# A change to a kernel

A Trainium2 kernel in raw Bass. Each change is traced through the code before it is run; then its result is given, and at the end why.

## The inputs

From the reference program:

~~~python
kernel_name = 'mk_flamingo_gated_d1_seqx_r4_6d0349'
~~~

The reference program's inputs, by name, type and shape:

~~~text
x: float32 [4, 512, 256]
ctx_1024: float32 [4, 1024, 256]
g_xattn: float32 [1]
g_ffn: float32 [1]
L0_xattn_Wq: float32 [256, 256]
L0_xattn_bq: float32 [256]
L0_xattn_Wk: float32 [256, 256]
L0_xattn_bk: float32 [256]
L0_xattn_Wv: float32 [256, 256]
L0_xattn_bv: float32 [256]
L0_xattn_Wo: float32 [256, 256]
L0_xattn_bo: float32 [256]
L0_ffn_gate_w: float32 [256, 8]
L0_ffn_gate_b: float32 [8]
L0_ffn_sw1: float32 [1, 256, 512]
L0_ffn_sb1: float32 [1, 512]
L0_ffn_sw2: float32 [1, 256, 256]
L0_ffn_sb2: float32 [1, 256]
L0_ffn_rw1: float32 [8, 256, 512]
L0_ffn_rb1: float32 [8, 512]
L0_ffn_rw2: float32 [8, 256, 256]
L0_ffn_rb2: float32 [8, 256]
~~~

## The kernel

This version passes the check below. Parts that the changes do not touch are left out, as marked.

~~~python
import math
from contextlib import ExitStack
import concourse.bass as bass
from concourse import mybir
F32 = mybir.dt.float32
F32R = mybir.dt.float32r
BF16 = mybir.dt.bfloat16
ALU = mybir.AluOpType
ACT = mybir.ActivationFunctionType
X_AXIS = mybir.AxisListType.X
P = 128
NB, NQ, NK, D = 4, 512, 1024, 256
NH, DH = 16, 16
DT = D // P
QT = NQ // P
KT = NK // P
HG = 4
NG = NH // HG
UNITS = NB * NG
TERMS = ((0, 0), (0, 1), (1, 0), (1, 1), (0, 2), (2, 0))
SROWS = len(TERMS) * DH
MROWS = SROWS + 3
VW = 32
NE = 9
NR = NE - 1
FF = 256
EARLY = 3
WCOLS = DT * 2 * FF + DT * D
BLK = 512
EPS = 1e-5
SCALE = 1.0 / DH ** 0.5
def build(nc, x, ctx_in, gates, wqkv, bqkv, wo, bo, gate_w, gate_b, wexp, b1, b2, ident, tri, out):
    dram = lambda name, shape, dt: nc.dram_tensor(name, shape, dt, kind="Internal").ap()
# ... lines 34 to 38 left out
    with ExitStack() as es:
        sb = lambda name, shape, dt=F32, st=es: st.enter_context(nc.sbuf_tensor(name, shape, dt))
        ps = lambda name, shape, st=es: st.enter_context(nc.psum_tensor(name, shape, F32))
        sem = lambda name: es.enter_context(nc.semaphore(name))
        xs = sb("xs", [P, NB * QT, D])
        idn = sb("idn", [P, P])
        eW1H = sb("eW1H", [P, EARLY, DT, 2 * FF], F32R)
        eW1L = sb("eW1L", [P, EARLY, DT, 2 * FF], F32R)
        eW2H = sb("eW2H", [P, EARLY, DT, D], F32R)
        eW2L = sb("eW2L", [P, EARLY, DT, D], F32R)
        wraw = sb("wraw", [P, 2, WCOLS])
        trimask = sb("trimask", [P, NR, NR])
        tg_in = sb("tg_in", [P, 2])
        tg = sb("tg", [P, 2])
        bq_s = sb("bq_s", [P, 3, DT])
        gb_s = sb("gb_s", [NR, 1])
        gw_raw = sb("gw_raw", [P, DT, NR])
        gwH = sb("gwH", [P, DT, NR], F32R)
        gwL = sb("gwL", [P, DT, NR], F32R)
        blank = sb("blank", [P, 1])
        none = sb("none", [HG * QT, 1])
        stats = sb("stats", [P, QT, 6])
        mv = sb("mv", [P, QT, 2])
        veps = sb("veps", [P, QT])
        std = sb("std", [P, QT])
        rstd = sb("rstd", [P, QT])
        nt = sb("nt", [P, QT])
        sa = ExitStack()
        a_names = [("parts", [P, 3, DT, 3, BLK], BF16), ("vst", [P, 4, 2, NH, VW], F32), ("kf", [P, 2, BLK], F32),
                   ("wA_raw", [P, 3, DT, D], F32), ("ctxt", [P, 2, QT, D], F32), ("zA", [P, QT, D], F32),
                   ("wAH", [P, 3, DT, D], F32R), ("wAL", [P, 3, DT, D], F32R), ("tH", [P, 3, DT, BLK], F32R),
                   ("tL", [P, 3, DT, BLK], F32R)]
        parts, vst, kf, wA_raw, ctxt, zA, wAH, wAL, tH, tL = (sb(*a, sa) for a in a_names)
        sa.close()
        nbytes = lambda shape, dt: (2 if dt == BF16 else 4) * math.prod(shape[1:])
        z_names = [("zTH", [P, 2, DT, BLK], F32R), ("zTL", [P, 2, DT, BLK], F32R), ("a_in", [P, QT, D], F32),
                   ("aT", [P, DT, BLK], F32), ("wo_s", [P, DT, D], F32), ("bo_s", [P, D], F32),
                   ("z2", [P, QT, D], F32), ("pt", [P, 4, QT, NR], F32), ("small", [P, 3, QT], F32),
                   ("cmp", [P, 2, QT * NR, NR], F32), ("rank", [P, QT * NR], F32), ("cwT", [NE, 2, BLK], F32),
                   ("b1_s", [P, NE, 4], F32), ("b2_s", [NE, D], F32)]
        zTH, zTL, a_in, aT, wo_s, bo_s, z2, pt, small, cmp, rank, cwT, b1_s, b2_s = (sb(*a) for a in z_names)
        lT = cmp[0:NR].rearrange("e a r n -> e (a r n)")
        sB = ExitStack()
        b_names = [("pr", [P, 4, HG, NQ], F32), ("vt", [P, NG, KT, HG * VW], F32), ("osb", [P, NQ], F32),
                   ("rden", [P, QT * HG], F32), ("ast", [P, 2, QT, HG * DH], F32)]
        pr, vt, osb, rden, ast = (sb(*b, sB) for b in b_names)
        over = sum(nbytes(a, t) for _, a, t in a_names) - sum(nbytes(a, t) for _, a, t in z_names + b_names)
        if over > -64:
            sb("gap", [P, over // 4 + 32], F32, sB)
        mneg = sb("mneg", [P, 2, HG * QT], F32, sB)
# ... lines 89 to 96 left out
        lW2L = sb("lW2L", [P, NE - EARLY, DT, D], F32R)
        cwb = sb("cwb", [P, 2, BLK])
        sil = sb("sil", [P, 2, BLK])
        g = sb("g", [P, 2, BLK])
        gH = sb("gH", [P, 2, 2, BLK], F32R)
        gL = sb("gL", [P, 2, 2, BLK], F32R)
        yT = aT
        o_s = z2
        pa = ExitStack()
        psT = ps("psT", [P, DT, BLK], pa)
        psF = ps("psF", [P, DT, BLK], pa)
        psV = ps("psV", [P, 2, 2, D], pa)
        pa.close()
# ... lines 110 to 113 left out
        pb.close()
        psX = ps("psX", [P, 2, BLK])
        psH = ps("psH", [P, 2, 2, BLK])
        psY = ps("psY", [P, 2, BLK])
        psE = psO[:].rearrange("p a t -> p (a t)")
        consts = sem("consts"); idn_in = sem("idn_in")
        wkv_in = sem("wkv_in"); wq_in = sem("wq_in")
        x0_in = sem("x0_in"); x_in = sem("x_in")
        ctx_ld = [sem("ctx_in0"), sem("ctx_in1")]
        c_in = sem("c_in"); v_ld = [sem(f"unit_v_in{s}") for s in range(NG)]
        wA_hi = sem("wA_hi"); wA_ok = sem("wA_ok")
        gw_ok = sem("gw_ok")
        dchain = sem("dve_chain")
        tanh_ok = sem("tanh_ok")
        var_ok = sem("var_ok"); std_ok = sem("std_ok"); z_ok = sem("z_ok")
        t_full = sem("t_full"); t_hi = sem("t_hi"); t_split = sem("t_split")
        f_full = sem("f_full"); f_taken = sem("f_taken"); r_ok = sem("r_ok"); k_ok = sem("k_parts_ok")
        v_full = sem("v_full"); v_taken = sem("v_taken")
        qk_st = [sem(f"parts_stored{c}") for c in range(3)]
        v_st = [sem(f"v_stored{s}") for s in range(4)]
        pads = sem("pads"); ones_k = sem("ones_k"); cw_ones = sem("cw_ones")
        unit_ld = [sem(f"unit_in{s}") for s in range(NG)]
        m_ld = [sem(f"max_in{s}") for s in range(NG)]
        m_full = sem("m_full"); m_free = sem("m_free")
        mt_full = sem("mt_full"); mt_copied = sem("mt_copied"); mt_split = sem("mt_split"); m_chain = sem("m_chain"); none_ok = sem("none_ok")
        s_full = sem("s_full"); e_done = sem("exp_done")
        pv_done = sem("pv_done")
        o_copied = sem("o_copied"); ot_full = sem("ot_full"); o_taken = sem("o_taken")
# ... lines 142 to 155 left out
        def w1(e, part):
            return (eW1H, eW1L)[part][:, e] if e < EARLY else (lW1H, lW1L)[part][:, e - EARLY]
        def w2(e, part):
            return (eW2H, eW2L)[part][:, e] if e < EARLY else (lW2H, lW2L)[part][:, e - EARLY]
        def cw_of(b):
            return cwT[:, bass.ds(b % 2, 1)].rearrange("e a t -> e (a t)")
        TILES = HG * QT
        FIRST = 12
        REST = TILES - FIRST
        AHEAD = TILES + FIRST
        MAX_TURN = 2
        MAX_COPY = 3
        LEAD = 2
        EARLY_PLACES = [(NB - 2, 1, place) for place in ("v1", "v3", "f0", "f1")]
        EARLY_PLACES += [(NB - 2, 2, place) for place in ("f0", "f1")]
        EARLY_PLACES += [(NB - 1, c, place) for c in range(2) for place in ("v1", "v2", "v3", "f0", "f1")]
        def early_tiles(b, c, place):
            if not isinstance(b, int):
                return []
            return [i for i, where in enumerate(EARLY_PLACES) if where == (b, c, place)]
        def max_tiles(u, step):
            for j in (2 * step, 2 * step + 1):
                yield (j, 1, FIRST + j) if j < REST else (j, 2, j - REST)
        def exists(last, u):
            return not last or u < NG
        block = es.enter_context(nc.Block())
        @block.sync
        def _(sp):
            sp.dma_start(ctxt[:, 0], ctx_in[0, 0:BLK].rearrange("(t p) d -> p t d", p=P)).then_inc(ctx_ld[0], 16)
            sp.dma_start(idn[:], ident).then_inc(idn_in, 16)
            sp.dma_start(wA_raw[:, 1:3], wqkv[:, 1:3]).then_inc(wkv_in, 16)
            sp.dma_start(ctxt[:, 1], ctx_in[0, BLK:2 * BLK].rearrange("(t p) d -> p t d", p=P)).then_inc(ctx_ld[1], 16)
            sp.dma_start(wA_raw[:, 0], wqkv[:, 0]).then_inc(wq_in, 16)
            sp.dma_start(xs[:, 0:QT, :], x[0].rearrange("(t p) d -> p t d", p=P)).then_inc(x0_in, 16)
            sp.dma_start(tg_in[:], gates).then_inc(consts, 16)
            sp.dma_start(bq_s[:], bqkv).then_inc(consts, 16)
            sp.dma_start(gw_raw[:], gate_w).then_inc(consts, 16)
            sp.dma_start(gb_s[:], gate_b).then_inc(consts, 16)
            sp.dma_start(trimask[:], tri).then_inc(consts, 16)
            for b in range(1, NB):
                sp.dma_start(xs[:, b * QT:(b + 1) * QT, :],
                             x[b].rearrange("(t p) d -> p t d", p=P)).then_inc(x_in, 16)
            def stores(b, load_next, before_last=None):
                if load_next:
                    for h in range(2):
                        sp.wait_ge(t_full, 6 * b + 2 * h + 2)
                        sp.dma_start(ctxt[:, h], ctx_in[b + 1, h * BLK:(h + 1) * BLK].rearrange(
                            "(t p) d -> p t d", p=P)).then_inc(ctx_ld[h], 16)
                for c in range(3):
                    if c == 2 and before_last:
                        before_last()
                    if c < 2:
                        for s in range(2):
                            slot = 2 * c + s
                            sp.wait_ge(v_taken, 2 + 4 * b + slot + 1)
                            sp.dma_start(v_pad[b, 2 * slot:2 * slot + 2].rearrange("t p c -> p t c"),
                                         vst[:, slot].rearrange("p t h v -> p t (h v)")).then_inc(v_st[slot], 16)
                    for m in range(DT):
                        sp.wait_ge(k_ok, 2 + 6 * b + 2 * c + m + 1)
                        dst = q_parts[b] if c == 2 else k_parts[b, :, :, c * BLK:(c + 1) * BLK]
                        sp.dma_start(dst[:, m * P:(m + 1) * P, :].rearrange("s p t -> p s t"),
                                     parts[:, c, m]).then_inc(qk_st[c], 16)
            def load_unit(b, u):
                for t, (qp, kp) in enumerate(TERMS):
                    rows = slice(t * DH, (t + 1) * DH)
                    heads = slice(u * HG * DH, (u + 1) * HG * DH)
                    sp.dma_start(qst[rows, u], q_parts[b, qp, heads, :].rearrange("(h d) t -> d h t", d=DH)
                                 ).then_inc(unit_ld[u], 16)
                    sp.dma_start(kst[rows, u], k_parts[b, kp, heads, :].rearrange("(h d) t -> d h t", d=DH)
                                 ).then_inc(unit_ld[u], 16)
            def load_values(b, u):
                sp.dma_start(vt[:, u], v_pad[b, :, :, u * HG * VW:(u + 1) * HG * VW].rearrange("k p c -> p k c")
                             ).then_inc(v_ld[u], 16)
            def load_max(b, u):
                for s in range(3):
                    sp.dma_start(qst[SROWS + s:SROWS + s + 1, u], msb[:, u % 2, s, :]).then_inc(m_ld[u], 16)
            def first_unit():
                for c in range(3):
                    sp.wait_ge(qk_st[c], 32 + 32)
                load_unit(0, 0)
# ... lines 236 to 240 left out
            def first_max():
                sp.wait_ge(mt_split, 1)
                load_max(0, 0)
            stores(NB - 1, False)
            first_max()
            sp.wait_ge(f_full, 6 + 6 * NB)
            for s in range(4):
                sp.wait_ge(v_st[s], 16 + 16)
# ... lines 249 to 258 left out
            def unit_dmas(b, u, last):
                if exists(last, u + 1):
                    sp.wait_ge(mt_split, 4 * b + u + 2)
                    load_max(b, (u + 1) % NG)
                if not last:
                    sp.wait_ge(pv_done, 4 + KT * (4 * b + u + 1))
                    load_unit(b + 1, u)
                    load_values(b + 1, u)
                sp.wait_ge(o_taken, 4 * b + u + 2)
                sp.dma_start(attn[b, :, :, u * HG * DH:(u + 1) * HG * DH], ast[:, u % 2]).then_inc(a_st[u % 2], 16)
# ... lines 269 to 282 left out
            def store_weights(b):
                sp.wait_ge(cwt_ok, b + 1)
                cols = bass.ds(b * BLK, BLK)
                sp.dma_start(cw_rows[:, cols], cw_of(b)[0:NR]).then_inc(cw_st, 16)
            def broadcast_weights(b, e):
                sp.wait_ge(g_ok, 2 + 18 * b + (2 * (e - 1) if e > 2 else 0))
                row = cw_rows[e - 1:e, bass.ds(b * BLK, BLK)]
                sp.dma_start(cwb[:, e % 2, :], row.to_broadcast([P, BLK])).then_inc(cwb_ld[e % 2], 16)
            def expert_dmas(b, last):
                for e in range(3, NE):
                    broadcast_weights(b, e)
                if not last:
                    sp.wait_ge(at_full, b + 2)
                    sp.dma_start(a_in[:], attn[(b + 2) % NB]).then_inc(a_ld, 16)
                    store_weights(b + 1)
                    sp.wait_ge(cw_st, 16 * (b + 2))
                    for e in (1, 2):
                        broadcast_weights(b + 1, e)
                sp.wait_ge(y_taken, b + 2)
                sp.dma_start(out[b].rearrange("(t p) d -> p t d", p=P), o_s[:]).then_inc(out_st, 16)
            sp.wait_ge(at_full, 1)
            sp.dma_start(a_in[:], attn[1]).then_inc(a_ld, 16)
            store_weights(0)
            sp.wait_ge(ot_full, UNITS)
            sp.wait_ge(cw_st, 16)
            for e in (1, 2):
                broadcast_weights(0, e)
            with sp.Fori(0, NB - 1) as b:
                expert_dmas(b, False)
            expert_dmas(NB - 1, True)
            sp.wait_ge(out_st, 16 + 16 * NB)
            sp.wait_ge(a_ld, 16 * (NB + 1))
        @block.gpsimd
        def _(pool):
            for s, n in ((f_full, 6), (t_split, 2), (f_taken, 2), (k_ok, 2), (v_taken, 2), (m_free, 2), (e_done, 2),
                         (pv_done, 4), (o_taken, 1), (g_ok, 2), (w2_done, 2), (y_taken, 1), (out_st, 16)):
                pool.sem_inc(s, n)
            for c in range(3):
                pool.sem_inc(qk_st[c], 32)
            for s in range(4):
                pool.sem_inc(v_st[s], 16)
            for s in range(2):
                pool.sem_inc(a_st[s], 16)
            nc.gpsimd.memset(none[:], 0.0).then_inc(none_ok, 1)
            pool.wait_ge(none_ok, 1)
            nc.gpsimd.memset(vst[:, :, :, :, DH:VW].rearrange("p a b h v -> p (a b h) v"), 0.0).then_inc(pool_c, 1)
            pool.wait_ge(pool_c, 1)
            nc.gpsimd.memset(vst[:, :, :, :, DH:DH + 1].rearrange("p a b h v -> p (a b h) v"), 1.0).then_inc(pads, 1)
            pool.wait_ge(pads, 1)
            nc.gpsimd.memset(kst[SROWS:MROWS], 1.0).then_inc(ones_k, 1)
            pool.wait_ge(ones_k, 1)
            def split_max(n, parity):
                pool.wait_ge(mt_copied, n + 1)
                nc.gpsimd.tensor_tensor(msb[:, parity, 0], mcp[:], none[:].to_broadcast([HG * QT, P]), ALU.subtract).then_inc(m_chain, 1)
                pool.wait_ge(m_chain, 3 * n + 1)
                nc.gpsimd.tensor_tensor(mcp[:], mcp[:], msb[:, parity, 0], ALU.subtract).then_inc(m_chain, 1)
                pool.wait_ge(m_chain, 3 * n + 2)
                nc.gpsimd.tensor_tensor(msb[:, parity, 1], mcp[:], none[:].to_broadcast([HG * QT, P]), ALU.subtract).then_inc(m_chain, 1)
                pool.wait_ge(m_chain, 3 * n + 3)
                nc.gpsimd.tensor_tensor(msb[:, parity, 2], mcp[:], msb[:, parity, 1], ALU.subtract
                                        ).then_inc(mt_split, 1)
            def third_parts(b):
                for c in range(3):
                    for m in range(DT):
                        pool.wait_ge(r_ok, 6 * b + 2 * c + m + 1)
                        nc.gpsimd.tensor_tensor(parts[:, c, m, 2], kf[:, m], parts[:, c, m, 1],
                                                ALU.subtract).then_inc(k_ok, 1)
            pool.wait_ge(z_ok, 1)
            nc.gpsimd.dma_start(wraw[:, 0], wexp[0]).then_inc(raw_ld[0], 16)
            nc.gpsimd.dma_start(wraw[:, 1], wexp[1]).then_inc(raw_ld[1], 16)
# ... lines 353 to 357 left out
            for s in range(4):
                pool.wait_ge(v_st[s], 16 + 16 * NB)
            pool.wait_ge(f_full, 6 + 6 * NB)
            nc.gpsimd.memset(cwT[:], 1.0).then_inc(cw_ones, 1)
            pool.wait_ge(cw_ones, 1)
            def prepare(e, r, outs):
                nw1 = DT * 2 * FF
                base = 1 + 3 * e
                hi1, lo1, hi2, lo2 = outs
                raw1, raw2 = wraw[:, r, 0:nw1], wraw[:, r, nw1:WCOLS]
                nc.gpsimd.tensor_copy(hi1, raw1).then_inc(pool_c, 1)
                pool.wait_ge(pool_c, base + 1)
                nc.gpsimd.tensor_tensor(lo1, raw1, hi1.bitcast(F32), ALU.subtract).then_inc(pool_c, 1)
                nc.gpsimd.tensor_copy(hi2, raw2).then_inc(pool_c, 1)
                pool.wait_ge(pool_c, base + 3)
                nc.gpsimd.tensor_tensor(lo2, raw2, hi2.bitcast(F32), ALU.subtract).then_inc(w_ok, 1)
                pool.wait_ge(w_ok, e + 1)
            def flat(tensors, e):
                return tuple(t[:, bass.ds(e, 1)].rearrange("p a k c -> p (a k c)") for t in tensors)
# ... lines 377 to 389 left out
            for s in range(2):
                pool.wait_ge(a_st[s], 16 + 16 * UNITS // 2)
            for e in range(EARLY, NE):
                r = e % 2
                pool.wait_ge(raw_ld[r], 16 * (e // 2 + 1))
                prepare(e, r, flat((lW1H, lW1L, lW2H, lW2L), e - EARLY))
                if e + 2 < NE:
                    nc.gpsimd.dma_start(wraw[:, r], wexp[e + 2]).then_inc(raw_ld[r], 16)
        @block.scalar
        def _(act):
            def sqrt_of(n):
                act.wait_ge(var_ok, n)
                nc.scalar.activation(std[:], veps[:], ACT.Sqrt).then_inc(std_ok, 1)
            def weights_high(part):
                nc.scalar.copy(wAH[:, part].rearrange("p a k c -> p (a k c)"),
                               wA_raw[:, part].rearrange("p a k c -> p (a k c)")).then_inc(wA_hi, 1)
            act.wait_ge(wkv_in, 16)
            weights_high(slice(1, 3))
            def high(b, c):
                act.wait_ge(f_full, 6 * b + 2 * c + 2)
                for k in range(DT):
                    act.wait_ge(t_full, 6 * b + 2 * c + k + 1)
                    nc.scalar.copy(tH[:, c, k], psT[:, k]).then_inc(t_hi, 1)
            def biased(b, c):
                for m in range(DT):
                    i = 6 * b + 2 * c + m
                    act.wait_ge(f_full, 6 + i + 1)
                    act.wait_ge(k_ok, i + 1)
                    act.wait_ge(qk_st[c], 32 * (b + 1))
                    bias = bq_s[:, 0 if c == 2 else 1, m:m + 1]
                    nc.scalar.activation(kf[:, m], psF[:, m], ACT.Identity, bias=bias)
                    nc.scalar.activation(parts[:, c, m, 0], psF[:, m], ACT.Identity,
                                         bias=bias).then_inc(f_taken, 1)
            def values(b, c):
                for s in range(2):
                    slot = 2 * c + s
                    act.wait_ge(v_full, 4 * b + slot + 1)
                    act.wait_ge(v_st[slot], 16 * (b + 1))
                    nc.scalar.copy(vst[:, slot, :, :, 0:DH], psV[:, s].rearrange("p t (h d) -> p t h d", d=DH)
                                   ).then_inc(v_taken, 1)
            def phase_a(b, last):
                values(b, 0)
                biased(b, 0)
                high(b, 2)
                if not last:
                    sqrt_of(b + 2)
                values(b, 1)
                biased(b, 1)
                if not last:
                    high(b + 1, 0)
                biased(b, 2)
                if not last:
                    high(b + 1, 1)
            def copy_max(n, parity):
                act.wait_ge(mt_full, n + 1)
                nc.scalar.copy(mcp[:], psO[0:TILES, parity, 0:P]).then_inc(mt_copied, 1)
            high(0, 0)
            high(0, 1)
# ... lines 448 to 458 left out
            def exponentials(s, slot, j):
                if j == 0:
                    act.wait_ge(pv_done, s + 1)
                act.wait_ge(s_full, 4 * s + j + 1)
                nc.scalar.activation(pr[:, slot, j], psS[:, j % 2], ACT.Exp, scale=SCALE).then_inc(e_done, 1)
            for s in range(LEAD):
                for j in range(HG):
                    exponentials(s, s % 4, j)
            def unit_exps(b, u, last):
                n = 4 * b + u
                for k in range(KT):
                    ahead = exists(last, u + (k + LEAD) // KT)
                    for j in range(HG):
# ... lines 472 to 476 left out
                        if k == KT - 1 and j == 1:
                            act.wait_ge(pv_done, 4 + KT * (n + 1))
                            nc.scalar.copy(osb[:], psO[:, u % 2]).then_inc(o_copied, 1)
                    if last and u == NG - 1 and k in router and k < KT - 1:
                        router[k](0)
            def r_attn(b):
                act.wait_ge(at_full, b + 1)
                for k in range(DT):
                    nc.scalar.activation(aT[:, k], psX[:, k], ACT.Identity,
                                         bias=bq_s[:, 2, k:k + 1]).then_inc(at_ok, 1)
            def r_sqrt(b):
                sqrt_of(NB + 1 + b)
            def r_high(b):
                act.wait_ge(zt_full, b + 1)
                for k in range(DT):
                    nc.scalar.copy(zTH[:, bass.ds(b % 2, 1), k].rearrange("p a c -> p (a c)"), psX[:, k]).then_inc(zt_hi, 1)
            def r_logits(b):
                act.wait_ge(lg_full, b + 1)
                nc.scalar.activation(lT[:], psX[0:NR, 0], ACT.Identity, bias=gb_s[:, 0:1]).then_inc(lg_sb, 1)
            def r_exp(b):
                act.wait_ge(d_ok, b + 1)
                nc.scalar.activation(pt[:, 1], pt[:, 0], ACT.Exp).then_inc(ex_ok, 1)
            def r_cwt(b):
                act.wait_ge(cwt_full, b + 1)
                nc.scalar.copy(cw_of(b)[0:NR], psX[0:NR, 0]).then_inc(cwt_ok, 1)
            router = {0: r_attn, 2: r_sqrt, 3: r_high, 4: r_logits, 5: r_exp, 7: r_cwt}
            with act.Fori(0, NB - 1) as b:
# ... lines 504 to 510 left out
            def silu(b, e, j):
                act.wait_ge(h_full, 18 * b + 2 * e + j + 1)
                nc.scalar.activation(sil[:, j], psH[:, j, 0], ACT.Silu, bias=b1_s[:, e, j:j + 1]).then_inc(sil_ok, 1)
            def gated_high(b, e, j):
                if j == 0:
                    act.wait_ge(w2_done, 9 * b + (e + 1 if e else 2))
                act.wait_ge(g_ok, 2 + 18 * b + 2 * e + j + 1)
                nc.scalar.copy(gH[:, e % 2, j], g[:, j]).then_inc(gh_ok, 1)
            def sum_copy(b):
                act.wait_ge(w2_done, 2 + 9 * (b + 1))
                for m in range(DT):
                    nc.scalar.copy(yT[:, m], psY[:, m]).then_inc(y_copied, 1)
            for s in range(2):
                act.wait_ge(a_st[s], 16 + 16 * UNITS // 2)
# ... lines 525 to 529 left out
            def experts(b, last):
                for e in range(1, NE):
                    for j in range(2):
                        silu(b, e, j)
                        gated_high(b, e, j)
                    if not last and e - 1 in router:
                        router[e - 1](b + 1)
                if not last:
                    silu(b + 1, 0, 0)
                sum_copy(b)
                if not last:
                    gated_high(b + 1, 0, 0)
                    silu(b + 1, 0, 1)
# ... lines 543 to 547 left out
        def _(dve):
            V = nc.vector
            def chain(ins, value):
                ins.then_inc(dchain, 1)
                dve.wait_ge(dchain, value)
            NORM1, NORM2 = 3, 7
            def variances(rows, base):
                V.memset(blank[:], 0.0)
                for t in range(QT):
                    last = V.bn_stats(stats[:, t], rows(t))
                chain(last, base + 1)
                V.memset(blank[:], 0.0)
                for t in range(QT):
                    last = V.bn_aggr(mv[:, t], stats[:, t])
                chain(last, base + 2)
                V.tensor_scalar(veps[:], mv[:, :, 1], EPS, None, ALU.add).then_inc(var_ok, 1)
            def normalise(rows, dst, done, nth, base):
                dve.wait_ge(std_ok, nth)
                chain(V.reciprocal(rstd[:], std[:]), base + 1)
                chain(V.tensor_tensor(nt[:], rstd[:], rstd[:], ALU.mult), base + 2)
                chain(V.tensor_tensor(nt[:], nt[:], veps[:], ALU.mult), base + 3)
                chain(V.tensor_scalar(nt[:], nt[:], -0.5, 1.5, ALU.mult, ALU.add), base + 4)
                chain(V.tensor_tensor(rstd[:], rstd[:], nt[:], ALU.mult), base + 5)
                for t in range(QT):
                    last = V.tensor_scalar(dst[:, t], rows(t), mv[:, t, 0:1], rstd[:, t:t + 1],
                                           ALU.subtract, ALU.mult)
                last.then_inc(done, 1)
            def x_rows(b):
                return lambda t: xs[:, bass.ds(b * QT + t, 1)].rearrange("p a d -> p (a d)")
            def low(b, c):
                for k in range(DT):
                    dve.wait_ge(t_hi, 6 * b + 2 * c + k + 1)
                    V.tensor_tensor(tL[:, c, k], psT[:, k], tH[:, c, k].bitcast(F32),
                                    ALU.subtract).then_inc(t_split, 1)
            def early_tile(i):
                dve.wait_ge(m_full, i + 1)
                V.tensor_reduce(mneg[:, 0, i:i + 1], psE, X_AXIS, ALU.max, negate=True).then_inc(m_free, 1)
            def early(b, c, place):
                for i in early_tiles(b, c, place):
                    early_tile(i)
            def second_parts(b, c, base):
                for t in range(QT):
                    early(b, c, f"v{t}")
                for m in range(DT):
                    early(b, c, f"f{m}")
                    dve.wait_ge(f_taken, 2 + 6 * b + 2 * c + m + 1)
                    chain(V.tensor_tensor(kf[:, m], kf[:, m], parts[:, c, m, 0], ALU.subtract), base + m + 1)
                    V.tensor_copy(parts[:, c, m, 1], kf[:, m]).then_inc(r_ok, 1)
            def weights_low(nth, part):
                dve.wait_ge(wA_hi, nth)
                V.tensor_tensor(wAL[:, part].rearrange("p a k c -> p (a k c)"),
                                wA_raw[:, part].rearrange("p a k c -> p (a k c)"),
                                wAH[:, part].bitcast(F32).rearrange("p a k c -> p (a k c)"),
                                ALU.subtract).then_inc(wA_ok, 1)
# ... lines 602 to 606 left out
            variances(x_rows(0), 0)
            normalise(x_rows(0), zA, z_ok, 1, 2)
            A_LINKS = 2 + 5 + 6
            def phase_a(b, last):
                base = b * A_LINKS + 7
                second_parts(b, 0, base)
                low(b, 2)
                if not last:
                    dve.wait_ge(x_in, 16 * (NB - 1))
                    variances(x_rows(b + 1), base + 2)
                    second_parts(b, 1, base + 4)
                    low(b + 1, 0)
                    normalise(x_rows(b + 1), zA, z_ok, b + 2, base + 6)
                    second_parts(b, 2, base + 11)
                    low(b + 1, 1)
                else:
                    second_parts(b, 1, base + 2)
                    second_parts(b, 2, base + 4)
# ... lines 625 to 633 left out
            def reduce_tile(t, parity, i):
                dve.wait_ge(m_full, t + 1)
                V.tensor_reduce(mneg[:, parity, i:i + 1], psM[:, i % 2], X_AXIS, ALU.max,
                                negate=True).then_inc(m_free, 1)
            for i in range(FIRST):
                reduce_tile(TILES + i, 1, i)
            B1 = B0
            U_LINKS = 1
            def unit(b, u, last):
# ... lines 643 to 653 left out
                o = psO[:, u % 2].rearrange("p (h v) -> p h v", v=VW)
                used = U_LINKS if exists(last, u + 1) else RL + 1
                chain(V.reciprocal(rden[:], o[:, :, DH]), links + used)
                dve.wait_ge(a_st[u % 2], 16 * (2 * b + u // 2 + 1))
                V.tensor_tensor(ast[:, u % 2].rearrange("p t (h d) -> p (t h) d", d=DH), o[:, :, 0:DH],
                                rden[:].unsqueeze(2).to_broadcast([P, QT * HG, DH]), ALU.mult).then_inc(o_taken, 1)
            def r_residual(b, base):
                if not isinstance(b, int):
                    dve.wait_ge(out_st, 16 * b)
                dve.wait_ge(wo_full, b + 1)
                V.tensor_tensor(z2[:], psX[:].rearrange("p a (t d) -> p (a t) d", d=D),
                                bo_s[:].unsqueeze(1).to_broadcast([P, QT, D]), ALU.add).then_inc(dchain, 1)
                dve.wait_ge(dchain, base + 1)
                rows = xs[:, bass.ds(b * QT, QT)]
                chain(V.scalar_tensor_tensor(out=rows, in0=z2[:], scalar=tg[:, 0:1], in1=rows, op0=ALU.mult,
                                             op1=ALU.add), base + 2)
                variances(x_rows(b), base + 2)
            def r_norm(b, base):
                normalise(x_rows(b), z2, z2_ok, NB + 1 + b, base)
            def r_low(b, base):
                for k in range(DT):
                    dve.wait_ge(zt_hi, 2 * b + k + 1)
                    V.tensor_tensor(zTL[:, bass.ds(b % 2, 1), k].rearrange("p a c -> p (a c)"), psX[:, k],
                                    zTH[:, bass.ds(b % 2, 1), k].bitcast(F32).rearrange("p a c -> p (a c)"),
                                    ALU.subtract).then_inc(zt_ok, 1)
            def r_shift(b, base):
                dve.wait_ge(lt_full, b + 1)
                lg = psX[:, 1, 0:QT * NR].rearrange("p (t e) -> p t e", e=NR)
                chain(V.tensor_reduce(small[:, 0], lg, X_AXIS, ALU.max, negate=True), base + 1)
                V.tensor_tensor(pt[:, 0], lg, small[:, 0].unsqueeze(2).to_broadcast([P, QT, NR]),
                                ALU.add).then_inc(d_ok, 1)
# ... lines 685 to 707 left out
            RL = 17
# ... lines 709 to 718 left out
            E_LINKS = 2 * NR + RL
            def gate(b, e, j, value):
                dve.wait_ge(sil_ok, 18 * b + 2 * e + j + 1)
                if e:
                    if j == 0:
                        dve.wait_ge(cwb_ld[e % 2], 16 * (4 * b + (e + 1) // 2))
                    chain(V.tensor_tensor(sil[:, j], sil[:, j], cwb[:, e % 2], ALU.mult), value)
                elif not isinstance(b, int):
                    dve.wait_ge(gl_ok, 18 * b - 1 + j)
                V.scalar_tensor_tensor(out=g[:, j], in0=psH[:, j, 1], scalar=b1_s[:, e, 2 + j:3 + j],
                                       in1=sil[:, j], op0=ALU.add, op1=ALU.mult).then_inc(g_ok, 1)
            def gated_low(b, e, j):
                dve.wait_ge(gh_ok, 18 * b + 2 * e + j + 1)
                V.tensor_tensor(gL[:, e % 2, j], g[:, j], gH[:, e % 2, j].bitcast(F32),
                                ALU.subtract).then_inc(gl_ok, 1)
# ... lines 734 to 738 left out
            def experts(b, last):
                links = C1 + E_LINKS * b
                count = 0
                for e in range(1, NE):
# ... lines 743 to 747 left out
                    gated_low(b, e, 0)
                    if not last and e - 1 in router:
                        f, before = router[e - 1]
                        f(b + 1, links + count)
                        count += {1: 4, 2: 5, 3: 0, 5: 1, 6: 7}[e - 1]
                gated_low(b, NE - 1, 1)
                if not last:
                    gate(b + 1, 0, 0, 0)
                    gate(b + 1, 0, 1, 0)
                    gated_low(b + 1, 0, 0)
                dve.wait_ge(yt_full, b + 1)
                if last:
                    dve.wait_ge(out_st, 16 * (b + 1))
                V.scalar_tensor_tensor(out=o_s[:], in0=psY[:].rearrange("p a (t d) -> p (a t) d", d=D),
                                       scalar=tg[:, 1:2], in1=xs[:, bass.ds(b * QT, QT)], op0=ALU.mult,
                                       op1=ALU.add).then_inc(y_taken, 1)
            with dve.Fori(0, NB - 1) as b:
                experts(b, False)
            experts(NB - 1, True)
        @block.tensor
        def _(pe):
            mm, tr = nc.tensor.matmul, nc.tensor.transpose
            pe.wait_ge(idn_in, 16)
            def turn(b, c):
                src = zA if c == 2 else ctxt[:, c]
                if c == 2:
                    pe.wait_ge(z_ok, b + 1)
                else:
                    pe.wait_ge(ctx_ld[c], 16 * (b + 1))
                for k in range(DT):
                    pe.wait_ge(t_split, 6 * b + 2 * c + k + 1)
                    for t in range(QT):
                        last = tr(psT[:, k, t * P:(t + 1) * P], src[:, t, k * P:(k + 1) * P], idn[:])
                    last.then_inc(t_full, 1)
            def turn_max(n, parity, tiles, first=False):
                pe.wait_ge(m_free, 2 + tiles)
                if not first:
                    pe.wait_ge(o_taken, n)
                tr(psO[0:TILES, parity, 0:P], mneg[:, parity], idn[:]).then_inc(mt_full, 1)
            def early(b, c, place):
                for i in early_tiles(b, c, place):
                    if i == 0:
                        pe.wait_ge(unit_ld[0], 16 * 12)
                    else:
                        pe.wait_ge(m_free, 2 + i)
                    h, qt = divmod(i, QT)
                    for half in range(2):
                        last = mm(psE[:, half * BLK:(half + 1) * BLK],
                                  qst[0:SROWS, 0, h, qt * P:(qt + 1) * P],
                                  kst[0:SROWS, 0, h, half * BLK:(half + 1) * BLK], start=True, stop=True)
                    last.then_inc(m_full, 1)
            def project(b, c):
                pe.wait_ge(t_split, 2 + 6 * b + 2 * c + 2)
                terms = ((wAH, tH), (wAL, tH), (wAH, tL))
                if c < 2:
                    for t in range(QT):
                        if t % 2 == 0:
                            pe.wait_ge(v_taken, 4 * b + 2 * c + t // 2 + 1)
                        for i, (wt, tt) in enumerate(terms):
                            for k in range(DT):
                                last = mm(psV[:, t // 2, t % 2], tt[:, c, k, t * P:(t + 1) * P], wt[:, 2, k],
                                          start=(i == 0 and k == 0), stop=(i == 2 and k == DT - 1))
                        if t % 2:
                            last.then_inc(v_full, 1)
                        early(b, c, f"v{t}")
                w = 0 if c == 2 else 1
                if c == 2:
                    pe.wait_ge(wA_ok, 2)
                for m in range(DT):
                    pe.wait_ge(f_taken, 6 * b + 2 * c + m + 1)
                    for i, (wt, tt) in enumerate(terms):
                        for k in range(DT):
                            last = mm(psF[:, m], wt[:, w, k, m * P:(m + 1) * P], tt[:, c, k],
                                      start=(i == 0 and k == 0), stop=(i == 2 and k == DT - 1))
                    last.then_inc(f_full, 1)
                    early(b, c, f"f{m}")
                    if m == 0 and c == 2 and isinstance(b, int) and b == NB - 1:
                        turn_max(0, 0, TILES, first=True)
            def phase_a(b, last):
                project(b, 0)
                turn(b, 2)
                project(b, 1)
                if not last:
                    turn(b + 1, 0)
                project(b, 2)
                if not last:
                    turn(b + 1, 1)
            turn(0, 0)
            turn(0, 1)
            pe.wait_ge(wA_ok, 1)
            with pe.Fori(0, NB - 2) as b:
                phase_a(b, False)
            phase_a(NB - 2, False)
            phase_a(NB - 1, True)
            def max_tile(t, slot, i):
                h, qt = divmod(i, QT)
                pe.wait_ge(m_free, t + 1)
                for half in range(2):
                    last = mm(psM[:, i % 2, half * BLK:(half + 1) * BLK],
                              qst[0:SROWS, slot, h, qt * P:(qt + 1) * P],
                              kst[0:SROWS, slot, h, half * BLK:(half + 1) * BLK], start=True, stop=True)
                last.then_inc(m_full, 1)
            def score_tile(s, slot, kt, j):
                pe.wait_ge(e_done, 4 * s + j + 1)
                mm(psS[:, j % 2], kst[:, slot, j, kt * P:(kt + 1) * P], qst[:, slot, j], start=True,
                   stop=True).then_inc(s_full, 1)
            pe.wait_ge(f_taken, 2 + 6 * NB)
            pe.wait_ge(v_taken, 2 + 4 * NB)
            pe.wait_ge(ones_k, 1)
            pe.wait_ge(unit_ld[1], 16 * 12)
            BEFORE = 5
# ... lines 859 to 866 left out
            def values(b, u, k):
                n = 4 * b + u
                if k == 0:
                    pe.wait_ge(mt_copied, n + 1)
                    pe.wait_ge(v_ld[u], 16 * (b + 1))
                pe.wait_ge(e_done, 2 + 4 * (8 * n + k + 1))
                for j in range(HG):
                    last = mm(psO[j * VW:(j + 1) * VW, u % 2], vt[:, u, k, j * VW:(j + 1) * VW], pr[:, k % 4, j],
                              start=(k == 0), stop=(k == KT - 1), skip_group_check=True)
                last.then_inc(pv_done, 1)
            def unit(b, u, last):
# ... lines 878 to 885 left out
                    def score(j):
                        if ahead:
                            score_tile(8 * n + k + LEAD, slot, kt, j)
# ... lines 889 to 902 left out
                for t in range(QT):
                    fin = tr(psO[:, u % 2, t * P:(t + 1) * P], osb[:, t * P:(t + 1) * P], idn[:])
                fin.then_inc(ot_full, 1)
            def r_attn(b):
                pe.wait_ge(a_ld, 16 * (b + 1))
                if not isinstance(b, int):
                    pe.wait_ge(cwt_ok, b)
                for k in range(DT):
                    for t in range(QT):
                        last = tr(psX[:, k, t * P:(t + 1) * P], a_in[:, t, k * P:(k + 1) * P], idn[:])
                last.then_inc(at_full, 1)
            def r_wo(b):
                pe.wait_ge(at_ok, 2 * b + 2)
                for t in range(QT):
                    for k in range(DT):
                        last = mm(psX[:, t // 2, (t % 2) * D:(t % 2 + 1) * D], aT[:, k, t * P:(t + 1) * P], wo_s[:, k],
                                  start=(k == 0), stop=(k == DT - 1))
                last.then_inc(wo_full, 1)
            def r_turn(b):
                pe.wait_ge(z2_ok, b + 1)
                for k in range(DT):
                    for t in range(QT):
                        last = tr(psX[:, k, t * P:(t + 1) * P], z2[:, t, k * P:(k + 1) * P], idn[:])
                last.then_inc(zt_full, 1)
            def zt(part, b, k):
                return (zTH, zTL)[part][:, bass.ds(b % 2, 1), k].rearrange("p a c -> p (a c)")
            def r_logits(b):
                pe.wait_ge(zt_ok, 2 * b + 2)
                for i, (wt, part) in enumerate(((gwH, 0), (gwL, 0), (gwH, 1))):
                    for k in range(DT):
                        last = mm(psX[0:NR, 0], wt[:, k], zt(part, b, k), start=(i == 0 and k == 0),
                                  stop=(i == 2 and k == DT - 1))
                last.then_inc(lg_full, 1)
            def r_lturn(b):
                pe.wait_ge(lg_sb, b + 1)
                for t in range(QT):
                    last = mm(psX[:, 1, t * NR:(t + 1) * NR], lT[:, t * P:(t + 1) * P], idn[0:NR, 0:NR],
                              start=True, stop=True)
                last.then_inc(lt_full, 1)
            def r_cturn(b):
                pe.wait_ge(cw_ok, b + 1)
                for t in range(QT):
                    last = tr(psX[0:NR, 0, t * P:(t + 1) * P], pt[:, 3, t], idn[:])
                last.then_inc(cwt_full, 1)
            router = {0: r_attn, 1: r_wo, 3: r_turn, 4: r_logits, 5: r_lturn, 7: r_cturn}
# ... lines 948 to 951 left out
            for u in range(NG):
                if u == NG - 1:
                    pe.wait_ge(c_in, 16 * 4)
                    pe.wait_ge(gw_ok, 1)
                    pe.wait_ge(m_free, 2 + UNITS * TILES)
                unit(NB - 1, u, True)
            def second(b, e, k, stop=False):
                pe.wait_ge(gl_ok, 18 * b + 2 * e + k + 1)
                if e == 0 and k == 0:
                    pe.wait_ge(y_taken, b + 1)
                for m in range(DT):
                    for i, (part, gt) in enumerate(((0, gH), (1, gH), (0, gL))):
                        last = mm(psY[:, m], w2(e, part)[:, k, m * P:(m + 1) * P], gt[:, e % 2, k],
                                  start=(e == 0 and k == 0 and i == 0), stop=(stop and i == 2))
                if k:
                    last.then_inc(w2_done, 1)
            def first(b, e, j):
                pe.wait_ge(g_ok, 18 * b + 2 * e + j + 1)
                for ab in range(2):
                    m = 2 * ab + j
                    for i, (wp, zp) in enumerate(((0, 0), (1, 0), (0, 1))):
                        for k in range(DT):
                            last = mm(psH[:, j, ab], w1(e, wp)[:, k, m * P:(m + 1) * P], zt(zp, b, k),
                                      start=(i == 0 and k == 0), stop=(i == 2 and k == DT - 1))
                last.then_inc(h_full, 1)
            def turn_sum(b):
                pe.wait_ge(y_copied, 2 * b + 2)
                for t in range(QT):
                    for m in range(DT):
                        last = tr(psY[:, t // 2, (t % 2) * D + m * P:(t % 2) * D + (m + 1) * P],
                                  yT[:, m, t * P:(t + 1) * P], idn[:])
                last.then_inc(yt_full, 1)
            def experts(b, last):
                for e in range(1, NE):
# ... lines 986 to 989 left out
                    second(b, e - 1, 1)
                    if not last and e - 1 in router:
                        router[e - 1](b + 1)
                if not last:
                    pe.wait_ge(zt_ok, 2 * b + 4)
                    first(b + 1, 0, 0)
# ... lines 996 to 999 left out
                second(b, NE - 1, 1, stop=True)
                if not last:
                    first(b + 1, 0, 1)
                turn_sum(b)
# ... lines 1004 to 1007 left out
            first(0, 0, 1)
            pe.wait_ge(o_taken, UNITS + 1)
            with pe.Fori(0, NB - 1) as b:
                experts(b, False)
            experts(NB - 1, True)
def kernel(x, ctx_1024, g_xattn, g_ffn, L0_xattn_Wq, L0_xattn_bq, L0_xattn_Wk, L0_xattn_bk, L0_xattn_Wv,
           L0_xattn_bv, L0_xattn_Wo, L0_xattn_bo, L0_ffn_gate_w, L0_ffn_gate_b, L0_ffn_sw1, L0_ffn_sb1,
           L0_ffn_sw2, L0_ffn_sb2, L0_ffn_rw1, L0_ffn_rb1, L0_ffn_rw2, L0_ffn_rb2):
    import numpy as np
    import concourse.bacc as bacc
    from concourse.bass_utils import run_bass_kernel_spmd
    def rows(w):
        w = np.asarray(w)
        return w.reshape(w.shape[0] // P, P, w.shape[1]).transpose(1, 0, 2)
    def spread(v, n=P):
        return np.broadcast_to(np.asarray(v), (n, np.asarray(v).shape[0]))
    w1 = np.concatenate([np.asarray(L0_ffn_sw1), np.asarray(L0_ffn_rw1)])
    w2 = np.concatenate([np.asarray(L0_ffn_sw2), np.asarray(L0_ffn_rw2)])
    b1 = np.concatenate([np.asarray(L0_ffn_sb1), np.asarray(L0_ffn_rb1)])
    arrays = {
        "x": x, "ctx": ctx_1024,
        "gates": spread(np.concatenate([np.asarray(g_xattn), np.asarray(g_ffn)])),
        "wqkv": np.stack([rows(np.asarray(w).T) for w in (L0_xattn_Wq, L0_xattn_Wk, L0_xattn_Wv)], axis=1),
        "bqkv": np.stack([np.asarray(v).reshape(DT, P).T for v in (L0_xattn_bq, L0_xattn_bk, L0_xattn_bv)], axis=1),
        "wo": rows(np.asarray(L0_xattn_Wo).T), "bo": spread(L0_xattn_bo),
        "gate_w": rows(L0_ffn_gate_w), "gate_b": np.asarray(L0_ffn_gate_b).reshape(NR, 1),
        "wexp": np.stack([np.concatenate([rows(a).reshape(P, -1), rows(c).reshape(P, -1)], axis=1)
                          for a, c in zip(w1, w2)]),
        "b1": b1.reshape(NE, 4, P).transpose(2, 0, 1),
        "b2": np.concatenate([np.asarray(L0_ffn_rb2), np.asarray(L0_ffn_sb2)]),
        "ident": np.eye(P, dtype=np.float32),
        "tri": np.broadcast_to(np.tril(np.ones((NR, NR), np.float32), -1), (P, NR, NR)),
    }
    arrays = {k: np.ascontiguousarray(v) for k, v in arrays.items()}
    nc = bacc.Bacc("TRN2", target_bir_lowering=False, num_devices=1)
    args = [nc.dram_tensor(k, v.shape, mybir.dt.from_np(v.dtype), kind="ExternalInput").ap()
            for k, v in arrays.items()]
    out = nc.dram_tensor("out", (NB, NQ, D), F32, kind="ExternalOutput").ap()
    build(nc, *args, out)
    r = run_bass_kernel_spmd(nc, [arrays], core_ids=[0])
    return r.results[0]["out"]
~~~

## The check

Each version is built for the chip and then run in the instruction-level simulator with its race detector on. The run must end, and the outputs must be finite and agree with the reference within bounds. A version can fail by a data race, a semaphore race, a deadlock, NaN or inf, wrong values, a read of memory that it has not written, or a refusal by the build. The simulator fills memory that was never written with NaN and refuses most reads of bytes that still belong to an earlier tile.

## Change 1, to the kernel above

~~~diff
--- before.py
+++ after.py
@@ -65,7 +65,7 @@
         nt = sb("nt", [P, QT])
         sa = ExitStack()
         a_names = [("parts", [P, 3, DT, 3, BLK], BF16), ("vst", [P, 4, 2, NH, VW], F32), ("kf", [P, 2, BLK], F32),
-                   ("wA_raw", [P, 3, DT, D], F32), ("ctxt", [P, 2, QT, D], F32), ("zA", [P, QT, D], F32),
+                   ("wA_raw", [P, 3, DT, D], F32), ("ctxt", [P, 2, DT, BLK], F32), ("zA", [P, QT, D], F32),
                    ("wAH", [P, 3, DT, D], F32R), ("wAL", [P, 3, DT, D], F32R), ("tH", [P, 3, DT, BLK], F32R),
                    ("tL", [P, 3, DT, BLK], F32R)]
         parts, vst, kf, wA_raw, ctxt, zA, wAH, wAL, tH, tL = (sb(*a, sa) for a in a_names)
@@ -181,10 +181,10 @@
         block = es.enter_context(nc.Block())
         @block.sync
         def _(sp):
-            sp.dma_start(ctxt[:, 0], ctx_in[0, 0:BLK].rearrange("(t p) d -> p t d", p=P)).then_inc(ctx_ld[0], 16)
+            sp.dma_start(ctxt[:, 0], ctx_in[0, :, 0:BLK].rearrange("(k p) t -> p k t", p=P)).then_inc(ctx_ld[0], 16)
             sp.dma_start(idn[:], ident).then_inc(idn_in, 16)
             sp.dma_start(wA_raw[:, 1:3], wqkv[:, 1:3]).then_inc(wkv_in, 16)
-            sp.dma_start(ctxt[:, 1], ctx_in[0, BLK:2 * BLK].rearrange("(t p) d -> p t d", p=P)).then_inc(ctx_ld[1], 16)
+            sp.dma_start(ctxt[:, 1], ctx_in[0, :, BLK:2 * BLK].rearrange("(k p) t -> p k t", p=P)).then_inc(ctx_ld[1], 16)
             sp.dma_start(wA_raw[:, 0], wqkv[:, 0]).then_inc(wq_in, 16)
             sp.dma_start(xs[:, 0:QT, :], x[0].rearrange("(t p) d -> p t d", p=P)).then_inc(x0_in, 16)
             sp.dma_start(tg_in[:], gates).then_inc(consts, 16)
@@ -198,9 +198,9 @@
             def stores(b, load_next, before_last=None):
                 if load_next:
                     for h in range(2):
-                        sp.wait_ge(t_full, 6 * b + 2 * h + 2)
-                        sp.dma_start(ctxt[:, h], ctx_in[b + 1, h * BLK:(h + 1) * BLK].rearrange(
-                            "(t p) d -> p t d", p=P)).then_inc(ctx_ld[h], 16)
+                        sp.wait_ge(t_split, 2 + 6 * b + 2 * h + 2)
+                        sp.dma_start(ctxt[:, h], ctx_in[b + 1, :, h * BLK:(h + 1) * BLK].rearrange(
+                            "(k p) t -> p k t", p=P)).then_inc(ctx_ld[h], 16)
                 for c in range(3):
                     if c == 2 and before_last:
                         before_last()
@@ -407,9 +407,12 @@
             weights_high(slice(1, 3))
             def high(b, c):
                 act.wait_ge(f_full, 6 * b + 2 * c + 2)
+                if c < 2:
+                    act.wait_ge(ctx_ld[c], 16 * (b + 1))
                 for k in range(DT):
-                    act.wait_ge(t_full, 6 * b + 2 * c + k + 1)
-                    nc.scalar.copy(tH[:, c, k], psT[:, k]).then_inc(t_hi, 1)
+                    if c == 2:
+                        act.wait_ge(t_full, 2 * b + k + 1)
+                    nc.scalar.copy(tH[:, c, k], psT[:, k] if c == 2 else ctxt[:, c, k]).then_inc(t_hi, 1)
             def biased(b, c):
                 for m in range(DT):
                     i = 6 * b + 2 * c + m
@@ -577,7 +580,7 @@
             def low(b, c):
                 for k in range(DT):
                     dve.wait_ge(t_hi, 6 * b + 2 * c + k + 1)
-                    V.tensor_tensor(tL[:, c, k], psT[:, k], tH[:, c, k].bitcast(F32),
+                    V.tensor_tensor(tL[:, c, k], psT[:, k] if c == 2 else ctxt[:, c, k], tH[:, c, k].bitcast(F32),
                                     ALU.subtract).then_inc(t_split, 1)
             def early_tile(i):
                 dve.wait_ge(m_full, i + 1)
@@ -768,16 +771,12 @@
         def _(pe):
             mm, tr = nc.tensor.matmul, nc.tensor.transpose
             pe.wait_ge(idn_in, 16)
-            def turn(b, c):
-                src = zA if c == 2 else ctxt[:, c]
-                if c == 2:
-                    pe.wait_ge(z_ok, b + 1)
-                else:
-                    pe.wait_ge(ctx_ld[c], 16 * (b + 1))
+            def turn(b):
+                pe.wait_ge(z_ok, b + 1)
                 for k in range(DT):
-                    pe.wait_ge(t_split, 6 * b + 2 * c + k + 1)
+                    pe.wait_ge(t_split, 6 * b + k + 1)
                     for t in range(QT):
-                        last = tr(psT[:, k, t * P:(t + 1) * P], src[:, t, k * P:(k + 1) * P], idn[:])
+                        last = tr(psT[:, k, t * P:(t + 1) * P], zA[:, t, k * P:(k + 1) * P], idn[:])
                     last.then_inc(t_full, 1)
             def turn_max(n, parity, tiles, first=False):
                 pe.wait_ge(m_free, 2 + tiles)
@@ -825,15 +824,9 @@
                         turn_max(0, 0, TILES, first=True)
             def phase_a(b, last):
                 project(b, 0)
-                turn(b, 2)
+                turn(b)
                 project(b, 1)
-                if not last:
-                    turn(b + 1, 0)
                 project(b, 2)
-                if not last:
-                    turn(b + 1, 1)
-            turn(0, 0)
-            turn(0, 1)
             pe.wait_ge(wA_ok, 1)
             with pe.Fori(0, NB - 2) as b:
                 phase_a(b, False)
@@ -1025,7 +1018,7 @@
     w2 = np.concatenate([np.asarray(L0_ffn_sw2), np.asarray(L0_ffn_rw2)])
     b1 = np.concatenate([np.asarray(L0_ffn_sb1), np.asarray(L0_ffn_rb1)])
     arrays = {
-        "x": x, "ctx": ctx_1024,
+        "x": x, "ctx": np.asarray(ctx_1024).transpose(0, 2, 1),
         "gates": spread(np.concatenate([np.asarray(g_xattn), np.asarray(g_ffn)])),
         "wqkv": np.stack([rows(np.asarray(w).T) for w in (L0_xattn_Wq, L0_xattn_Wk, L0_xattn_Wv)], axis=1),
         "bqkv": np.stack([np.asarray(v).reshape(DT, P).T for v in (L0_xattn_bq, L0_xattn_bk, L0_xattn_bv)], axis=1),
~~~

### Trace

1. The hunks, in order.
 - `a_names`: `ctxt` becomes `[P, 2, DT, BLK]`.
 - Two opening loads on `sync`: context arrives feature-major, still on `ctx_ld[0]` and `ctx_ld[1]`.
 - `stores`: the reload of `ctxt[:, h]` waits on `t_split` in place of `t_full`.
 - ACT `high`: for c < 2 it waits on `ctx_ld[c]` and copies `ctxt[:, c, k]`. For c == 2 it waits on `t_full` at `2 * b + k + 1`.
 - DVE `low`: the minuend is `ctxt` for c < 2.
 - PE `turn(b)`: `zA` only, waiting on `t_split` at `6 * b + k + 1`.
 - PE `phase_a`: four context turns are removed, two of them before the loop.
 - Host: `ctx` is transposed to (NB, D, NK).

2. Shapes and space. Old `ctxt` holds 2·4·256 = 2048 floats per partition, and the new one holds 2·2·512 = 2048. `over` and the overlay are unchanged. `ctx_in[0, :, 0:BLK]` is [256, 512]; `(k p) t -> p k t` gives [128, 2, 512], which matches `ctxt[:, 0]`. Partition p, block k holds feature k·128+p, as the transpose used to deliver in `psT[:, k]`. `wqkv` goes through `rows`, with the same feature order. The values agree.

3. Operands. `nc.scalar.copy(tH[:, c, k], ctxt[:, c, k])` reads SBUF fp32 and writes F32R in SBUF. The subtraction takes two SBUF tensors, both starting at partition 0, so the different-quadrant hazard does not arise. Both are legal.

4. Does ACT read `ctxt` after its load? `act.wait_ge(ctx_ld[c], 16 * (b + 1))` stands before the loop: 16 for batch 0, 32 for batch 1, 64 for batch 3. Each half has one DMA in flight per semaphore, so the full 16 marks that load. DVE reads after `t_hi`, which ACT raises after its copy. The read is ordered on both engines.

5. Can the reload overwrite bytes still being read? Positions on `t_split` follow 6b+2c+k, with an offset of 2 from the pool. With that offset in place, `2 + 6 * b + 2 * h + 2` is 4 for b=0 h=0 (both `low(0,0)` results), 6 for h=1, 10 for b=1 h=0 and 18 for b=2 h=1. Each covers the last DVE read of that half, and ACT's copy precedes it through `t_hi`. Even if 4 were reached by DVE alone, `low(0,0)` would be done. The overwrite is safe.

6. Is the new `psT` wait right? `turn(b)` overwrites the results of `turn(b-1)`. Entry (b-1, 2, k) has index 6b-2+k, so its completion brings `t_split` to 2+6b-2+k+1 = 6b+k+1, exactly the new value. For b=1, k=0 that is 7; for b=3, k=1 it is 20. `t_full` now gains two per batch, so ACT's 2b+k+1 is 1, 2 for batch 0 and 7, 8 for batch 3. The banks `psT[:, 0]` and `psT[:, 1]` are distinct, and DVE follows ACT through `t_hi`, so no bank conflict appears.

7. Other buffers. `tH[:, c]` for batch b waits for `f_full` at 6b+2c+2, which is the initial 6 plus the projections through (b-1, c). `tL` follows that through `t_hi`. `zA` is rewritten by `normalise` after `low(b, 2)`, which depends on PE's transposes through `t_full` and `t_hi`. These all hold.

8. Does the later reload create a cycle? `stores(1)` waits for `low(1,1)`, the last act of DVE's `phase_a(0)`. That needs `ctx_ld[1]` at 32, issued at the start of `stores(0)`, and `biased(0, 2)`, whose `qk_st[2]` wait of 32 is met by the initial count. Nothing in `stores(1)` feeds it. `stores(2)` has the same shape with 64 from the earlier stores. No cycle.

9. What left with the removed turns? Old `turn(0, 0)` began with `pe.wait_ge(t_split, 6 * b + 2 * c + k + 1)`, value 1. Before any DVE increment, only the pool's `(t_split, 2)` could meet it. PE then raised `t_full`, ACT raised `t_hi`, and DVE raised `t_split`. Thus the pool's increment was ordered before every DVE increment. Does another path keep that order?

10. The printed new path for `low(0, 0)` is `ctx_ld[0]` from sync, `f_full` at 2, ACT's copy, `t_hi`, then DVE. The pool link is `f_full`, but the list reads `((f_full, 6), (t_split, 2), ...)`: `f_full` is raised before `t_split`. Passing the `f_full` wait therefore says nothing of the next `sem_inc`. ACT's `wkv_in` is a DMA count. Lines 602 to 606 of DVE are left out; no printed wait supplies the order.

11. By hand: `high(0,0)` and `high(0,1)` need only `f_full` and the two loads, so DVE can post four increments without PE. PE's `project(0, 0)` waits for 4, and so does sync's first reload. That 4 can be the pool's 2 plus DVE's first two, or DVE's four with the pool's 2 still outstanding. Two different sets of increments meet one wait. The Trainium skill's architecture page says engines run in parallel and synchronise only through semaphores, so the short delay between two pool instructions is timing, not order.

12. Is this merely how the passing code treats initial counts? `f_taken` and `v_taken` are waited for by PE before ACT's increments; `e_done` by PE before ACT's; `g_ok` by PE before the gates. For `m_free`, the first early tile depends on `unit_ld[0]`, behind `qk_st` at 64, whose initial count follows `m_free` in pool order. Those have an ordering path; `t_split` has lost its own.

13. Weighing. Data, shapes, PSUM and progress close. Left is the pool's initial `t_split` increment, unordered with DVE's first four, against the wait for 4 in PE and sync. The data would be ready in either case, so wrong values are not expected. A detector that asks which increments can meet a wait should report a semaphore race at the start. Doubt remains over unseen DVE lines and over how strictly increments from two engines are judged.

Verdict before the run: it fails with a semaphore race (chance of passing: 36 in 100).

### Result

The version failed with a semaphore race.

~~~text
SemaphoreRace: SP (I-67) waits for semaphore $123 t_split >= 4, which can be met by Pool (I-638) (incremented it to 2), DVE (I-2477) (incremented it to 3), DVE (I-2479) (incremented it to 4) and also by DVE (I-2477) (incremented it to 3), DVE (I-2479) (incremented it to 4), DVE (I-2481) (incremented it to 5), DVE (I-2483) (incremented it to 6): on hardware the wait may pass after either.
~~~

## Trying a fix

Steps 9 to 11 found it: `Pool (I-638)` is the initial `(t_split, 2)`, the four DVE lines are `low(0, 0)` and `low(0, 1)`, and SP's `>= 4` is `stores` at b=0, h=0. Raising `t_split` before `f_full` restores the order through ACT.

~~~diff
--- before.py
+++ after.py
@@ -315,5 +315,5 @@
         @block.gpsimd
         def _(pool):
-            for s, n in ((f_full, 6), (t_split, 2), (f_taken, 2), (k_ok, 2), (v_taken, 2), (m_free, 2), (e_done, 2),
+            for s, n in ((t_split, 2), (f_full, 6), (f_taken, 2), (k_ok, 2), (v_taken, 2), (m_free, 2), (e_done, 2),
                          (pv_done, 4), (o_taken, 1), (g_ok, 2), (w2_done, 2), (y_taken, 1), (out_st, 16)):
                 pool.sem_inc(s, n)
~~~

ACT's first `f_full` wait can be met only by the pool's 6, now raised after `t_split`. ACT's copy, `t_hi` and DVE follow, so every DVE increment comes after the pool's 2, and the waits for 4 in SP and PE count one set. No count or space changes. PE still raises `f_full` only after `f_taken`, which stays later in the list. The remaining risk is a fault hidden by this one or by left-out lines. Chance of passing: 88 in 100.

The patched version passed the check.

The pass confirms that Pool's 2 now precedes DVE's increments through ACT's `f_full` wait. That cures the fault. It makes ACT's first context copy wait for one more Pool increment, and gives up no part of change 1. A wait for `t_split` at 2 at the head of `low` would also do (not run). The data on a chip are not tested, as the patched version was not run on one.

## Why change 1 failed

The rule: an increment that a wait need not count, and that could stand in for increments it counts, must be ordered after the wait or after the increments counted; Pool's 2 was neither. Before the change, `turn(0, 0)` held PE at `t_split` 1.

Only the checker objects: Pool gives at most 2, so 4 needs DVE's first two, and VectorE is strict FIFO (Trainium skill, PSUM page). `low(0, 0)` is done either way (not run on a chip).

The trace in hindsight. The verdict before the run was right. Steps 9 to 11 decided it: the lost wait for 1, `f_full` raised before `t_split`, and the two ways to reach 4. Step 9 is loose in one word: old `turn(0, 0)` began with its wait on `ctx_ld[0]`, and the `t_split` wait for 1 came next; the order that it gave is as the step says.

Step 10 left open whether DVE lines 602 to 606 supply the order; the message shows that they do not. Step 13's doubt about how strictly increments from two engines are judged is settled: the checker refuses them where two different sets of them can meet one wait. Step 13's view that the data would be ready either way agrees with the count, 4 - 2 = 2.

To carry over. When a change removes the first wait on a semaphore that one engine presets and another raises, check that some other path still orders the preset before those increments, or holds back until after the wait those that could stand in for the preset; a wait on a semaphore preset earlier in the same list does not.
